# A change to a kernel

A Trainium2 kernel in Tile for eight cores. Each change is traced through the code before it is run; then its result is given, and at the end why.

## The inputs

From the reference program:

~~~python
kernel_name = 'mk_metaformer_d1_conv_nhwc256_r2_303303'
~~~

The reference program's inputs, by name, type and shape, before any split over the cores:

~~~text
x: bfloat16 [1, 64, 128, 128]
L0_conv_ln_w: bfloat16 [64, 128, 128]
L0_conv_ln_b: bfloat16 [64, 128, 128]
L0_conv_wq: bfloat16 [128, 64]
L0_conv_wk: bfloat16 [128, 64]
L0_conv_wv: bfloat16 [128, 64]
L0_conv_wb: bfloat16 [4, 64]
L0_conv_wg_w: bfloat16 [128, 64]
L0_conv_wg_b: bfloat16 [128]
L0_conv_wrep_w: bfloat16 [64, 128]
L0_conv_wrep_b: bfloat16 [64]
L0_ffn_Wg: bfloat16 [128, 8]
L0_ffn_bg: bfloat16 [8]
L0_ffn_W1: bfloat16 [8, 128, 512]
L0_ffn_b1: bfloat16 [8, 512]
L0_ffn_W2: bfloat16 [8, 512, 128]
L0_ffn_b2: bfloat16 [8, 128]
~~~

## The kernel

This version passes the check below.

~~~python
from contextlib import ExitStack
import concourse.bass as bass
import concourse.tile as tile
from concourse import mybir
from concourse.libnrt import PhysicalAddress, get_dma_mask_from_physical, logical_to_physical_core_id
from concourse.masks import make_identity
F32 = mybir.dt.float32
BF16 = mybir.dt.bfloat16
AF = mybir.ActivationFunctionType
ALU = mybir.AluOpType
AX = mybir.AxisListType
GROUPS = [list(range(8))]
NODE = 128
PSUM = bass.MemoryType.PSUM
def input_shard_spec():
    every = ("core_a", "core_b", "hbm")
    return {
        "x": (None, None, every, None),
        "L0_conv_ln_w": (None, every, None),
        "L0_conv_ln_b": (None, every, None),
    }
def kernel(tc, ins, outs):
    nc = tc.nc
    out = outs[0]
    V, S, T, G = nc.vector, nc.scalar, nc.tensor, nc.gpsimd
    def w(name):
        return ins["L0_" + name]
    with ExitStack() as es:
        const = es.enter_context(tc.tile_pool(name="const", bufs=1))
        work = es.enter_context(tc.tile_pool(name="work", bufs=2))
        es1 = es.enter_context(ExitStack())
        ps = {"a": es1.enter_context(tc.tile_pool(name="psA", bufs=3, space=PSUM)),
              "b": es1.enter_context(tc.tile_pool(name="psB", bufs=2, space=PSUM))}
        def bankA(shape, dt, name):
            return ps["a"].tile(shape, dt, name=name, tag="a")
        def bankB(shape, dt, name):
            return ps["b"].tile(shape, dt, name=name, tag="b")
        def bankY(shape, dt, name):
            return ps["y"].tile(shape, dt, name=name, tag="y")
        PE, ACT, DVE = mybir.EngineType.PE, mybir.EngineType.Activation, mybir.EngineType.DVE
        es.enter_context(tc.manual_schedule(engines={PE, ACT, DVE, mybir.EngineType.Pool}))
        ones = const.tile([128, 512], BF16, name="ones")
        V.memset(ones[:], 1.0)
        xs = const.tile([128, 8, 128], BF16, name="xs")
        lw = const.tile([128, 8, 128], BF16, name="lw")
        lb = const.tile([128, 8, 128], BF16, name="lb")
        for dst, src in ((xs, ins["x"][0]), (lw, w("conv_ln_w")), (lb, w("conv_ln_b"))):
            for ih in range(2):
                (nc.sync, nc.scalar)[ih].dma_start(out=dst[64 * ih:64 * ih + 64], in_=src[:, 8 * ih:8 * ih + 8, :])
            if dst is xs:
                S.preload_act_table_set("natural_log_exp_and_others")
        wn = const.tile([128, 4, 2, 64], BF16, name="wn")
        wb_n = const.tile([4, 2, 64], BF16, name="wb_n")
        wrep_n = const.tile([64, 128], BF16, name="wrep_n")
        gbr = const.tile([128, 128], BF16, name="gbr")
        rb16 = const.tile([128, 1], BF16, name="rb16")
        b1n = const.tile([32, 128], BF16, name="b1n")
        b2 = const.tile([8, 128], BF16, name="b2")
        Wg = const.tile([128, 8], BF16, name="Wg")
        bg = const.tile([1, 8], BF16, name="bg")
        W1 = const.tile([128, 8, 512], BF16, name="W1")
        W2 = const.tile([128, 8, 4, 128], BF16, name="W2")
        ident = const.tile([128, 128], BF16, name="ident")
        make_identity(nc, ident[:])
        V.memset(gbr[:], 0.0)
        for n, k in ((2, "wq"), (3, "wk"), (None, "wb"), (0, "wv"), (1, "wg_w")):
            G.dma_start(out=wb_n[:] if n is None else wn[:, n],
                        in_=w("conv_" + k)[:, :].unsqueeze(1).broadcast_to([4 if n is None else 128, 2, 64]))
        for ih in range(2):
            nc.sync.dma_start(out=gbr[64 * ih:64 * ih + 1, :], in_=w("conv_wg_b")[:].unsqueeze(0))
        for ih in range(2):
            nc.sync.dma_start(out=rb16[64 * ih:64 * ih + 64], in_=w("conv_wrep_b")[:].unsqueeze(1))
        nc.sync.dma_start(out=wrep_n[:], in_=w("conv_wrep_w")[:, :])
        nc.sync.dma_start(out=Wg[:], in_=w("ffn_Wg")[:, :])
        nc.sync.dma_start(out=bg[:], in_=w("ffn_bg")[:].unsqueeze(0))
        nc.sync.dma_start(out=b1n[:], in_=w("ffn_b1")[:, :].rearrange("e (c p) -> (e c) p", p=128))
        nc.sync.dma_start(out=b2[:], in_=w("ffn_b2")[:, :])
        onesf = const.tile([128, 128], F32, name="onesf")
        V.memset(onesf[:], 1.0)
        mhalf = const.tile([128, 4], F32, name="mhalf")
        V.memset(mhalf[:], -0.5)
        eps1 = const.tile([128, 1], F32, name="eps1")
        V.memset(eps1[:], 1e-6)
        eps2 = const.tile([128, 1], F32, name="eps2")
        V.memset(eps2[:], 1e-5)
        VT = const.tile([128, 16, 4, 33], BF16, name="VT")
        V.memset(VT[:, :, :, 32:33], 1.0)
        nms = const.tile([128, 8, 32], BF16, name="nms")
        V.memset(nms[:], 0.0)
        nmT = const.tile([128, 2, 128], BF16, name="nmT")
        V.memset(nmT[:], 0.0)
        dum = bankB([128, 512], F32, "dum")
        def busy(n, dst=dum[:], cols=512):
            for _ in range(n):
                T.matmul(dst, lhsT=ones[:, 0:128], rhs=ones[:, 0:cols], start=True, stop=True, skip_group_check=True)
        def stats(src, name):
            n = src.shape[1]
            st = work.tile([128, n, 6], F32, name=name + "st")
            mv = work.tile([128, n, 2], F32, name=name + "mv")
            for il in range(n):
                V.bn_stats(out=st[:, il, :], in_=src[:, il, :])
            for il in range(n):
                V.bn_aggr(out=mv[:, il, :], in_=st[:, il, :])
            return mv
        mv = stats(xs, "c")
        ln = work.tile([128, 8], F32, name="ln")
        ve = work.tile([128, 8], F32, name="ve")
        rs = work.tile([128, 8], F32, name="rs")
        wT = const.tile([128, 4, 128], BF16, name="wT")
        wr = const.tile([128, 4, 128], BF16, name="wr")
        wbT = const.tile([128, 4], BF16, name="wbT")
        S.activation(ln[:], mv[:, :, 1], AF.Ln, bias=eps1[:])
        S.activation(rs[:], ln[:], AF.Exp, scale=-0.5)
        busy(11)
        pT = bankB([128, 2, 128], BF16, "pT")
        for n in range(2):
            T.transpose(pT[:, n, :], wn[:, 2 + n, :, :].rearrange("o t c -> o (t c)"), ident[:])
        busy(3)
        pB = bankA([128, 4], BF16, "pB")
        T.transpose(pB[:], wb_n[:].rearrange("o t c -> o (t c)"), ident[0:4, 0:4])
        S.copy(wbT[:], pB[:])
        S.mul(wT[:, 2], pT[:, 0], float(32 ** -0.5))
        S.copy(wT[:, 3], pT[:, 1])
        y2b = work.tile([128, 8], F32, name="y2b")
        y2s = work.tile([128, 1], F32, name="y2s")
        V.tensor_scalar_add(ve[:], mv[:, :, 1], 1e-6)
        V.reciprocal(ve[:], ve[:])
        V.scalar_tensor_tensor(out=y2b[:], in0=ve[:], scalar=1.0, in1=mv[:, :, 1], op0=ALU.mult, op1=ALU.mult, accum_out=y2s[:])
        pv = bankA([16, 1], F32, "pv")
        T.matmul(pv[:], lhsT=onesf[:, 0:16], rhs=y2s[:], start=True, stop=True)
        vmsg = work.tile([16, 1], F32, name="vmsg")
        vall = work.tile([128, 1], F32, name="vall")
        bmsg = const.tile([16, 512], BF16, name="bmsg")
        Ball = const.tile([128, 512], BF16, name="Ball")
        BTall = const.tile([128, 4, 8, 16], BF16, name="BTall")
        yw = const.tile([128, 8, 128], BF16, name="yw")
        nmr = work.tile([128, 8], F32, name="nmr")
        V.scalar_tensor_tensor(out=nmr[:], in0=mv[:, :, 0], scalar=-1.0, in1=rs[:], op0=ALU.mult, op1=ALU.mult)
        pbt0 = bankA([128, 2, 512], F32, "pbt0")
        def bias_mm(src, at, ic):
            for il in range(4 * ic, 4 * ic + 4):
                for ih in range(2):
                    p = slice(64 * ih, 64 * ih + 64)
                    T.matmul(pbt0[:, ih, at + 4 * il:at + 4 * il + 4], lhsT=src[p, il, :], rhs=wbT[p, :], start=True, stop=True)
        for ic in range(2):
            bias_mm(lb, 32, ic)
        Cb = work.tile([128, 2, 32], F32, name="Cb")
        def yrow(il, eng=V):
            if eng is S:
                S.activation(yw[:, il, :], xs[:, il, :], AF.Identity, scale=rs[:, il:il + 1], bias=nmr[:, il:il + 1])
            else:
                eng.tensor_scalar(out=yw[:, il, :], in0=xs[:, il, :], scalar1=mv[:, il, 0:1],
                                  scalar2=rs[:, il:il + 1], op0=ALU.subtract, op1=ALU.mult)
        yrow(0)
        V.tensor_copy(vmsg[:], pv[:])
        yrow(1)
        yrow(3)
        yrow(2, S)
        S.copy(Cb[:], pbt0[:, :, 32:64])
        yrow(5, S)
        yrow(7, S)
        V.tensor_mul(yw[:, 0:4], yw[:, 0:4], lw[:, 0:4])
        yrow(4)
        yrow(6)
        BT = const.tile([128, 4, 16], BF16, name="BT")
        BT2 = const.tile([128, 4, 4, 4], BF16, name="BT2")
        btmsg = const.tile([128, 4, 16], BF16, name="btmsg")
        rg = const.tile([128, 1], F32, name="rg")
        Q = const.tile([128, 16, 128], BF16, name="Q")
        K = const.tile([128, 16, 128], BF16, name="K")
        th = const.tile([128, 16, 128], BF16, name="th")
        def flat(src, p, ic):
            return src[p, 4 * ic:4 * ic + 4, :].rearrange("p a b -> p (a b)")
        pq_ = {}
        def qkv(k):
            for n in range(2):
                if not k:
                    pq_[n] = bankA([128, 2, 512], F32, "pqk")
                for ih in range(2):
                    p = slice(64 * ih, 64 * ih + 64)
                    T.matmul(pq_[n][:, ih], lhsT=(wT, wr)[k][p, 2 + n, :], rhs=flat((lb, yw)[k], p, 0), start=not k, stop=bool(k))
        def qk_out(c, n, eng):
            eng((Q, K)[n][:, 4 * c:4 * c + 4, :].rearrange("p a b -> p (a b)"), pq_[n][:, c // 2])
        def gmm(dst, ih, ic):
            p = slice(64 * ih, 64 * ih + 64)
            T.matmul(dst, lhsT=ones[p, 0:128], rhs=gbr[p, :].unsqueeze(1).broadcast_to([64, 4, 128]),
                     start=True, stop=False, skip_group_check=True)
        def vgmm(dst, n, ih, ic, a):
            p = slice(64 * ih, 64 * ih + 64)
            T.matmul(dst[:, a, :], lhsT=lb[p, 4 * ic + a, :], rhs=wT[p, n, :], start=(n == 0), stop=False, skip_group_check=True)
            T.matmul(dst[:, a, :], lhsT=yw[p, 4 * ic + a, :], rhs=wr[p, n, :], start=False, stop=(a == 3 or n == 0),
                     skip_group_check=True)
        def values(ih, ic):
            pvv = bankB([128, 4, 128], F32, "pvv")
            for a in range(4):
                vgmm(pvv, 0, ih, ic, a)
            g = 4 * (2 * ih + ic)
            return lambda: S.copy(VT[:, g:g + 4, :, 0:32], pvv[:].rearrange("p a (h c) -> p a h c", h=4))
        def qk1(c, n):
            ih, ic = divmod(c, 2)
            p = slice(64 * ih, 64 * ih + 64)
            pq = bankB([128, 512], F32, "pq")
            T.matmul(pq[:], lhsT=wT[p, 2 + n, :], rhs=flat(lb, p, ic), start=True, stop=False)
            T.matmul(pq[:], lhsT=wr[p, 2 + n, :], rhs=flat(yw, p, ic), start=False, stop=True)
            return lambda: S.copy((Q, K)[n][:, 4 * c:4 * c + 4, :].rearrange("p a b -> p (a b)"), pq[:])
        def gates(ih, ic):
            g = 2 * ih + ic
            pgg = bankB([128, 4, 128], F32, "pgg")
            gmm(pgg[:], ih, ic)
            for a in range(4):
                vgmm(pgg, 1, ih, ic, a)
            def rest():
                S.activation(th[:, 4 * g:4 * g + 4], pgg[:], AF.Tanh, scale=0.5)
                gplus(g)
            return rest
        def gplus(g):
            rows = th[:, 4 * g:4 * g + 4].rearrange("p a c -> p (a c)")
            G.tensor_add(rows, rows, ones[:])
        order = (0, 2, 1, 3)
        s1t, s2t, PTt, ot_, o_ = {}, {}, {}, {}, {}
        def hrow(u, z):
            h = 2 * (u % 2) + z
            return h, slice(32 * h, 32 * h + 32)
        def scores(u1, u2, bias1=True, idle=0):
            todo = []
            if u1 is not None:
                s1t[u1] = bankA([128, 2, 4, 128], F32, "sc")
                todo.append((u1, s1t[u1], Q, K))
                busy(idle, s1t[u1][:, 0].rearrange("p a b -> p (a b)"))
            if u2 is not None:
                s2t[u2] = bankA([128, 2, 4, 128], F32, "sc")
                todo.append((u2, s2t[u2], K, Q))
            for a in range(4):
                for u, t, L, R in todo:
                    for z in range(2):
                        h, hp = hrow(u, z)
                        i = 4 * order[u // 2] + a
                        T.matmul(t[:, z, a, :], lhsT=L[hp, i, :], rhs=R[hp, i, :], start=(a == 0), stop=False,
                                 tile_position=(32 * h, 0), skip_group_check=True)
            if bias1:
                biases(u1, u2)
        def biases(u1, u2):
            for r in range(4):
                for z in range(2):
                    if u1 is not None:
                        h, hp = hrow(u1, z)
                        T.matmul(s1t[u1][:, z, :, 32 * r:32 * r + 32], lhsT=BTall[hp, r].rearrange("p q i -> p (q i)"),
                                 rhs=ident[hp, hp].unsqueeze(1).broadcast_to([32, 4, 32]), start=False, stop=True,
                                 tile_position=(32 * h, 0), skip_group_check=True)
                for z in range(2):
                    if u2 is not None:
                        h, hp = hrow(u2, z)
                        T.matmul(s2t[u2][:, z].rearrange("p a (q r i) -> p a q r i", r=4, i=4)[:, :, :, r, :],
                                 lhsT=Ball[hp, 128 * r:128 * r + 128],
                                 rhs=ident[hp, hp].rearrange("p (q i) -> p q i", i=4).unsqueeze(1).broadcast_to([32, 4, 8, 4]),
                                 start=False, stop=False, tile_position=(32 * h, 0), skip_group_check=True)
        wrepT = const.tile([128, 64], BF16, name="wrepT")
        b1T = const.tile([128, 32], F32, name="b1T")
        wrep_p = const.tile([64, 4, 32], BF16, name="wrep_p")
        with tc.collective(replica_groups=GROUPS, shared_outs=[vall[:], Ball[:], BTall[:]], sems=3) as cc:
            inc = cc.remote_dma_broadcast_einops(vall[:], vmsg[:], remote_sem=cc.sems[0], repeat="R p f -> S (R p) f")
            cc.wait_inc(cc.sems[0], inc, acquire=[vall[:]])
            sel8 = const.tile([128, 8], BF16, name="sel8")
            sel = const.tile([128, 8, 128], BF16, name="sel")
            G.tensor_add(sel8[:], ident[:, 0:8], ident[:, 32:40])
            for t in (64, 96):
                G.tensor_add(sel8[:], sel8[:], ident[:, t:t + 8])
            G.tensor_copy(sel[:], sel8[:].unsqueeze(2).broadcast_to([128, 8, 128]))
            G.tensor_copy(wrep_p[:], wrep_n[:].rearrange("o (c h) -> o h c", h=4))
            if True:
                V.tensor_mul(yw[:, 4:8], yw[:, 4:8], lw[:, 4:8])
                pT2 = bankB([128, 2, 128], BF16, "pT")
                for n in range(2):
                    T.transpose(pT2[:, n, :], wn[:, n, :, :].rearrange("o t c -> o (t c)"), ident[:])
                qkv(0)
                pg = bankB([128, 1], F32, "pg")
                T.matmul(pg[:], lhsT=onesf[:], rhs=vall[:], start=True, stop=True)
                S.activation(rg[:], pg[:], AF.Ln, scale=1.0 / (16 * 8192), bias=eps2[:])
                S.activation(rg[:], rg[:], AF.Exp, scale=-0.5)
                S.mul(wr[:, 2:4], wT[:, 2:4], rg[:])
                for ic in range(2):
                    bias_mm(yw, 0, ic)
                qkv(1)
                S.copy(wT[:, 0:2], pT2[:])
                S.mul(wr[:, 0:2], wT[:, 0:2], rg[:])
                V.scalar_tensor_tensor(out=BT[:].rearrange("p h (t i) -> p t i h", t=2),
                                       in0=pbt0[:, :, 0:32].rearrange("p t (i h) -> p t i h", h=4), scalar=rg[:],
                                       in1=Cb[:].rearrange("p t (i h) -> p t i h", h=4), op0=ALU.mult, op1=ALU.add)
                V.tensor_copy(BT2[:].rearrange("p r h i -> p h r i"), BT[:].rearrange("p h (r i) -> p h r i", i=4))
                pmv = bankB([128, 4, 16], F32, "pmv")
                for r in range(4):
                    for h in range(4):
                        T.matmul(pmv[32 * h:32 * h + 32, r, :], lhsT=ident[:, 32 * r:32 * r + 32], rhs=BT[:, h, :], start=True,
                                 stop=True, tile_position=(0, 32 * h), skip_group_check=True)
                V.tensor_copy(btmsg[:], pmv[:])
                qk_out(0, 0, S.copy)
                qk_out(0, 1, V.tensor_copy)
                inc2 = cc.remote_dma_broadcast_einops(BTall[:], btmsg[:], remote_sem=cc.sems[1], repeat="R p r i -> S p r R i")
                pbm = bankB([16, 4, 128], BF16, "pbm")
                for r in range(4):
                    T.transpose(pbm[:, r, :], BT2[:, r].rearrange("p h i -> p (h i)"), ident[:])
                last_bmsg = V.tensor_copy(bmsg[:], pbm[:].rearrange("p r k -> p (r k)"))
                inc = cc.remote_dma_broadcast_einops(Ball[:], bmsg[:], remote_sem=cc.sems[2], repeat="R (h i) f -> S (h R i) f",
                                                     sizes={"h": 4})
                qk_out(2, 0, S.copy)
                qk_out(2, 1, S.copy)
                S.preload_act_table_set("exp_and_others")
                scores(0, None, bias1=False, idle=2)
            cc.wait_inc(cc.sems[1], inc2, acquire=[BTall[:]])
            cc.wait_inc(cc.sems[2], inc, acquire=[Ball[:]])
        for e in range(0, 8, 2):
            for dst, src in ((W1, w("ffn_W1")[e:e + 2].rearrange("e d h -> d e h")),
                             (W2, w("ffn_W2")[e:e + 2].rearrange("e (c p) d -> p e c d", p=128))):
                d = nc.sync.dma_start(out=dst[:, e:e + 2], in_=src)
                tc.add_manual_dep(d.ins, last_bmsg.ins.name,
                                  mybir.DependencyInfo(mybir.DependencyClass.Sync, mybir.DependencyReason.DATA), reason="queue")
        rb = const.tile([128, 1], F32, name="rb")
        G.tensor_copy(rb[:], rb16[:])
        bg4 = const.tile([1, 4, 8], BF16, name="bg4")
        G.tensor_copy(bg4[:], bg[:].unsqueeze(1).broadcast_to([1, 4, 8]))
        t_all = const.tile([128, 8, 128], F32, name="t_all")
        tnT = const.tile([128, 8, 128], BF16, name="tnT")
        wd = const.tile([128, 8, 8], F32, name="wd")
        def mx(u):
            V.tensor_reduce(out=nms[:, u, 0:8].rearrange("p (z i) -> p z i", z=2), in_=s1t[u][:], axis=AX.X, op=ALU.max, negate=True)
        def neg(u):
            for q in range(4):
                p = slice(32 * q, 32 * q + 32)
                V.transpose(out=nmT[p, u % 2, p], in_=nms[p, u, :])
        def ex(u):
            for z in range(2):
                for a in range(4):
                    T.matmul(s2t[u][:, z, a, :], lhsT=sel[:, 4 * z + a, :], rhs=nmT[:, u % 2], start=False, stop=True,
                             skip_group_check=True)
            PTt[u] = work.tile([128, 2, 4, 128], BF16, name="PT")
            S.activation(PTt[u][:], s2t[u][:], AF.Exp)
        def pvmm(u):
            g = order[u // 2]
            po = bankB([128, 4, 2, 33], F32, "po")
            for a in range(4):
                for z in range(2):
                    T.matmul(po[:, a, z, :], lhsT=PTt[u][:, z, a, :], rhs=VT[:, 4 * g + a, hrow(u, z)[0], :], start=True, stop=True)
            return po
        def rzs(u, po):
            rz = work.tile([128, 4, 2], F32, name="rz")
            V.reciprocal(rz[:], po[:, :, :, 32])
            return rz
        def pvout(u, po, rz):
            g = order[u // 2]
            o1 = work.tile([128, 4, 2, 32], BF16, name="o1")
            V.tensor_tensor(out=o1[:], in0=po[:, :, :, 0:32], in1=rz[:].unsqueeze(3).broadcast_to([128, 4, 2, 32]), op=ALU.mult)
            if u % 2 == 0:
                o_[g] = work.tile([128, 4, 4, 32], BF16, name="o", bufs=3)
            hs = slice(2 * (u % 2), 2 * (u % 2) + 2)
            G.tensor_tensor(out=o_[g][:, :, hs, :], in0=o1[:],
                            in1=th[:, 4 * g:4 * g + 4, :].rearrange("p a (h c) -> p a h c", h=4)[:, :, hs, :], op=ALU.mult)
        def otr(*gs, eng=S.copy, bank=bankB):
            pt = bank([128, len(gs), 4, 128], BF16, "pt")
            ot = work.tile([128, len(gs), 4, 128], BF16, name=f"ot{len(gs)}")
            for n, g in enumerate(gs):
                for a in range(4):
                    T.transpose(pt[:, n, a, :], o_[g][:, a].rearrange("p h c -> p (h c)"), ident[:])
                ot_[g] = ot[:, n]
            return lambda: eng(ot[:], pt[:])
        def wrep(ic, bank=bankB, idle=0):
            pr = bank([128, 4, 128], F32, "pr")
            busy(idle, pr[:])
            for ih in range(2):
                T.matmul(pr[64 * ih:64 * ih + 64], lhsT=wrepT[:], rhs=ot_[2 * ih + ic], start=True, stop=True,
                         tile_position=(0, 64 * ih))
            V.scalar_tensor_tensor(out=t_all[:, 4 * ic:4 * ic + 4, :], in0=pr[:], scalar=rb[:],
                                   in1=xs[:, 4 * ic:4 * ic + 4, :], op0=ALU.add, op1=ALU.add)
        def rstd(mv):
            y = work.tile([128, 4], F32, name="ny")
            v = work.tile([128, 4], F32, name="nv")
            G.tensor_scalar_add(v[:], mv[:, :, 1], 1e-5)
            G.tensor_tensor(out=y[:], in0=v[:], in1=mhalf[:], op=ALU.pow)
            return y
        def norm(ic, mv, rs, act=()):
            tn = work.tile([128, 4, 128], BF16, name="tn")
            if act:
                nm = work.tile([128, 4], F32, name="nm")
                V.scalar_tensor_tensor(out=nm[:], in0=mv[:, :, 0], scalar=-1.0, in1=rs[:], op0=ALU.mult, op1=ALU.mult)
            for il in range(4):
                src = t_all[:, 4 * ic + il, :]
                if il in act:
                    S.activation(tn[:, il, :], src, AF.Identity, scale=rs[:, il:il + 1], bias=nm[:, il:il + 1])
                else:
                    V.tensor_scalar(out=tn[:, il, :], in0=src, scalar1=mv[:, il, 0:1], scalar2=rs[:, il:il + 1],
                                    op0=ALU.subtract, op1=ALU.mult)
            return tn
        def tokens(ic, tn, eng, pt=None):
            pt = pt or bankB([128, 4, 128], BF16, "ptn")
            for il in range(4):
                T.transpose(pt[:, il, :], tn[:, il, :], ident[:])
            eng(tnT[:, 4 * ic:4 * ic + 4], pt[:])
        def gate(ic):
            sl = slice(4 * ic, 4 * ic + 4)
            pl = bankB([128, 4, 8], F32, "pl")
            T.matmul(pl[:], lhsT=ones[0:1, 0:128], rhs=bg4[:], start=True, stop=False, skip_group_check=True)
            for il in range(4):
                T.matmul(pl[:, il, :], lhsT=tnT[:, 4 * ic + il, :], rhs=Wg[:], start=False, stop=(il == 3), skip_group_check=True)
            lg = work.tile([128, 4, 8], F32, name="lg")
            V.tensor_copy(lg[:], pl[:])
            mx8 = work.tile([128, 4, 8], F32, name="mx8")
            for il in range(4):
                V.max(out=mx8[:, il, :], in_=lg[:, il, :])
            ms = work.tile([128, 4], F32, name="ms")
            V.tensor_add(ms[:], mx8[:, :, 0], mx8[:, :, 1])
            dl = work.tile([128, 4, 8], F32, name="dl")
            V.scalar_tensor_tensor(out=dl[:], in0=ms[:].unsqueeze(2).broadcast_to([128, 4, 8]), scalar=-0.5, in1=lg[:],
                                   op0=ALU.mult, op1=ALU.add)
            mk = work.tile([128, 4, 8], F32, name="mk")
            V.tensor_tensor(out=mk[:], in0=lg[:], in1=mx8[:, :, 1:2].broadcast_to([128, 4, 8]), op=ALU.is_ge)
            V.tensor_scalar_mul(mk[:], mk[:], 0.5)
            def rest():
                S.activation(dl[:], dl[:], AF.Tanh)
                V.scalar_tensor_tensor(out=wd[:, sl], in0=dl[:], scalar=1.0, in1=mk[:], op0=ALU.add, op1=ALU.mult)
                wdb = work.tile([128, 4, 8], BF16, name="wdb")
                G.tensor_copy(wdb[:], wd[:, sl])
                return wdb
            return rest
        def wdt(wdb):
            pw = bankB([8, 4, 128], BF16, "pw")
            for il in range(4):
                T.transpose(pw[:, il, :], wdb[:, il, :], ident[:])
            wdT = work.tile([8, 4, 128], BF16, name="wdT")
            V.tensor_copy(wdT[:], pw[:])
            return wdT
        def addb2(ic, wdT):
            tsl = t_all[:, 4 * ic:4 * ic + 4, :]
            p2 = bankB([128, 4, 128], F32, "p2")
            for il in range(4):
                T.matmul(p2[:, il, :], lhsT=wdT[:, il, :], rhs=b2[:], start=True, stop=True)
            V.tensor_add(tsl, tsl, p2[:])
        res = const.tile([128, 8, 128], BF16, name="res")
        left = [8] * 8
        class Unit:
            def __init__(self, e, lo, n):
                self.e, self.lo, self.n, self.hs, self.py, self.hold = e, lo, n, [], None, False
            def add(self):
                for r in range(4):
                    b = self.lo + r
                    left[b] -= 1
                    V.scalar_tensor_tensor(out=t_all[:, b, :], in0=self.py[:, r, :], scalar=wd[:, b, self.e:self.e + 1],
                                           in1=t_all[:, b, :], op0=ALU.mult, op1=ALU.add)
            def up(self, c, idle=0):
                e, lo, n = self.e, self.lo, self.n
                ph = bankA([128, n, 128], F32, "ph")
                busy(idle, ph[:])
                for q in range(0, n, 4):
                    m = min(4, n - q)
                    T.matmul(ph[:, q:q + m], lhsT=W1[:, e, 128 * c:128 * c + 128], rhs=tnT[:, lo + q:lo + q + m],
                             start=True, stop=True)
                hh = work.tile([128, n, 128], BF16, name="hh", bufs=10)
                S.activation(hh[:], ph[:], AF.Gelu, bias=b1T[:, 4 * e + c:4 * e + c + 1])
                self.hs.append(hh)
            def down_all(self):
                e, lo, n = self.e, self.lo, self.n
                py = bankY([128, n, 128], F32, "py")
                for k in range(4):
                    for q in range(n):
                        T.matmul(py[:, q, :], lhsT=self.hs[k][:, q, :], rhs=W2[:, e, k, :], start=(k == 0 and q == 0),
                                 stop=(k == 3), skip_group_check=True)
                for q in range(n):
                    left[lo + q] -= 1
                    V.scalar_tensor_tensor(out=res[:, lo + q, :], in0=py[:, q, :], scalar=wd[:, lo + q, e:e + 1],
                                           in1=t_all[:, lo + q, :], op0=ALU.mult, op1=ALU.add)
            def down(self, c):
                e, n = self.e, self.n
                for q in range(n * c // 4, n * (c + 1) // 4):
                    if q % 4 == 0:
                        self.py = bankY([128, min(4, n - q), 128], F32, "py")
                    for k in range(4):
                        T.matmul(self.py[:, q % 4, :], lhsT=self.hs[k][:, q, :], rhs=W2[:, e, k, :], start=(k == 0), stop=(k == 3))
                    if q % 4 == 3 or q == n - 1:
                        if self.hold:
                            continue
                        for r in range(q - q % 4, q + 1):
                            b = self.lo + r
                            left[b] -= 1
                            V.scalar_tensor_tensor(out=(t_all if left[b] else res)[:, b, :], in0=self.py[:, r % 4, :],
                                                   scalar=wd[:, b, e:e + 1], in1=t_all[:, b, :], op0=ALU.mult, op1=ALU.add)
        pieces = ((0, 4), (4, 2), (6, 2))
        evs = [const.tile([128, 8, n * 128], BF16, name=f"every{lo}") for lo, n in pieces]
        def phys(logical, node):
            return logical_to_physical_core_id(logical, node, trn_type="TRN2")
        same = all(phys(c, 0) == phys(c, 1) for c in range(NODE))
        def arms(engine):
            for arm in tc.SwitchCoreId([engine], n=NODE if same else 4 * NODE):
                rank = arm.logical % 8
                node = arm.node_id_4 & 1
                cores = [phys((arm.logical - rank + r) % NODE, node) for r in range(8)]
                yield rank, PhysicalAddress.from_phys(cores[0]), [get_dma_mask_from_physical(c, cores[0]) for c in cores]
        def send(cc, *ks):
            for rank, to, masks in arms(mybir.EngineType.Pool):
                for k in ks:
                    lo, n = pieces[k]
                    cc.remote_dma(evs[k][:, rank, :], res[:, lo:lo + n].rearrange("p a b -> p (a b)"), remote_sem=cc.sems[k],
                                  pid=to.pnc, routing_id=to.rid, dma_engine_mask=masks[rank])
                for k in ks if rank == 0 else ():
                    cc.wait_inc(cc.sems[k], sum(bin(m).count("1") for m in masks), acquire=[evs[k][:]])
        def write(cc, *ks):
            for rank, _, masks in arms(mybir.EngineType.SP):
                for k in ks if rank == 0 else ():
                    lo, n = pieces[k]
                    for ih in range(2):
                        dst = out[0].rearrange("c (r h i) j -> h c r i j", r=8, h=2)[ih][:, :, lo:lo + n, :]
                        nc.sync.dma_start(out=dst, in_=evs[k][64 * ih:64 * ih + 64].rearrange("p r (i j) -> p r i j", i=n))
        with tc.collective(replica_groups=GROUPS, shared_outs=[e[:] for e in evs], sems=3) as cc:
            if True:
                biases(0, None)
                mx(0)
                neg(0)
                scores(1, 0)
                values(0, 0)()
                def small():
                    pWb = bankB([128, 96], BF16, "pWb")
                    T.transpose(pWb[:, 0:64], wrep_p[:].rearrange("o h c -> o (h c)"), ident[0:64, 0:64])
                    T.transpose(pWb[:, 64:96], b1n[:], ident[0:32, 0:32])
                    def rest():
                        S.mul(wrepT[:], pWb[:, 0:64], 0.5)
                        S.copy(b1T[:], pWb[:, 64:96])
                    return rest
                later = ((lambda: gates(0, 0), lambda: gates(1, 0)), (lambda: values(1, 0), lambda: qk1(1, 0)), (lambda: qk1(1, 1), lambda: gates(0, 1)),
                         (lambda: values(0, 1), lambda: qk1(3, 0)), (lambda: qk1(3, 1), lambda: otr(0), small),
                         (lambda: otr(2), lambda: gates(1, 1)), (lambda: values(1, 1),), ())
                for u in range(8):
                    if u:
                        scores(u + 1 if u < 7 else None, u)
                    ex(u)
                    if u:
                        po = pvmm(u - 1)
                    if u < 7:
                        mx(u + 1)
                    if u == 6:
                        wrep(0, bankA)
                    if u and u < 6:
                        rz = rzs(u - 1, po)
                    if u == 6:
                        mv0 = stats(t_all[:, 0:4, :], "t")
                        rs0 = rstd(mv0)
                    if u < 7:
                        neg(u + 1)
                    if u == 7:
                        tn0 = norm(0, mv0, rs0)
                    if u > 5:
                        rz = rzs(u - 1, po)
                    if u:
                        pvout(u - 1, po, rz)
                    for f in later[u]:
                        f()()
                    if u == 6:
                        keep = bankA([128, 512], F32, "keep")
                        busy(5, keep[:])
                busy(4, keep[:])
                S.preload_act_table_set("gelu_and_others")
                po = pvmm(7)
                ptn = bankA([128, 4, 128], BF16, "ptn")
                tokens(0, tn0, V.tensor_copy, ptn)
                otr(1)()
                pvout(7, po, rzs(7, po))
                es1.close()
                ps.update({t: es.enter_context(tc.tile_pool(name="ps" + n, bufs=2, space=PSUM))
                           for t, n in (("a", "H"), ("b", "M"), ("y", "Y"))})
                units = [Unit(e, 0, 4) for e in range(3)] + [Unit(e, 0, 8) for e in range(3, 8)]
                units += [Unit(e, 4, 4) for e in range(2)] + [Unit(2, 4, 2), Unit(2, 6, 2)]
                last = units[-1]
                units[0].hold = True
                for k, u in enumerate(units):
                    for c in range(4):
                        u.up(c)
                        if k:
                            units[k - 1].down(c)
                        if (k, c) == (0, 1):
                            keep = bankB([128, 512], F32, "keep")
                            busy(1, keep[:])
                            ot3 = otr(3, eng=V.tensor_copy)
                            ot3()
                        if (k, c) == (0, 3):
                            wrep(1)
                            mv1 = stats(t_all[:, 4:8, :], "t")
                            rs1 = rstd(mv1)
                            rest = gate(0)
                        if (k, c) == (1, 2):
                            tn1 = norm(1, mv1, rs1)
                        if (k, c) == (1, 3):
                            wdb = rest()
                        if (k, c) == (4, 1):
                            wdT = wdt(wdb)
                        if (k, c) == (2, 2):
                            tokens(1, tn1, V.tensor_copy)
                            units[0].add()
                        if (k, c) == (4, 3):
                            addb2(0, wdT)
                        if (k, c) == (3, 0):
                            rest = gate(1)
                        if (k, c) == (3, 3):
                            wdb1 = rest()
                        if (k, c) == (9, 0):
                            wdT = wdt(wdb1)
                        if (k, c) == (9, 2):
                            addb2(1, wdT)
                    if u is units[-4]:
                        send(cc, 0)
                        write(cc, 0)
                send(cc, 1)
                last.down_all()
                send(cc, 2)
                write(cc, 1, 2)
~~~

## The check

Each version is built for the chip and then run in the instruction-level simulator with its race detector on. The run must end, and the outputs must be finite and agree with the reference within bounds. A version can fail by a data race, a semaphore race, a deadlock, NaN or inf, wrong values, a read of memory that it has not written, or a refusal by the build. The simulator fills memory that was never written with NaN and refuses most reads of bytes that still belong to an earlier tile. Tile gives a tile its slot at its first write; tiles of one tag take their slots in the order in which the code first writes them, while other ready work may be reordered; a deadlock over slots is found when the kernel is built.

## Change 1, to the kernel above

~~~diff
--- before.py
+++ after.py
@@ -512,8 +512,10 @@
                 biases(0, None)
                 mx(0)
                 neg(0)
-                scores(1, 0)
+                scores(1, 0, bias1=False)
                 values(0, 0)()
+                gates(0, 0)()
+                biases(1, 0)
                 def small():
                     pWb = bankB([128, 96], BF16, "pWb")
                     T.transpose(pWb[:, 0:64], wrep_p[:].rearrange("o h c -> o (h c)"), ident[0:64, 0:64])
@@ -522,12 +524,16 @@
                         S.mul(wrepT[:], pWb[:, 0:64], 0.5)
                         S.copy(b1T[:], pWb[:, 64:96])
                     return rest
-                later = ((lambda: gates(0, 0), lambda: gates(1, 0)), (lambda: values(1, 0), lambda: qk1(1, 0)), (lambda: qk1(1, 1), lambda: gates(0, 1)),
-                         (lambda: values(0, 1), lambda: qk1(3, 0)), (lambda: qk1(3, 1), lambda: otr(0), small),
-                         (lambda: otr(2), lambda: gates(1, 1)), (lambda: values(1, 1),), ())
+                def no():
+                    return lambda: None
+                pre = (no, lambda: qk1(1, 0), lambda: gates(1, 0), lambda: qk1(3, 1), lambda: values(0, 1), lambda: otr(2),
+                       small, no)
+                post = (lambda: values(1, 0), lambda: qk1(1, 1), lambda: qk1(3, 0), lambda: gates(0, 1), lambda: otr(0),
+                        lambda: gates(1, 1), lambda: values(1, 1), no)
                 for u in range(8):
                     if u:
                         scores(u + 1 if u < 7 else None, u)
+                    pre[u]()()
                     ex(u)
                     if u:
                         po = pvmm(u - 1)
@@ -548,8 +554,7 @@
                         rz = rzs(u - 1, po)
                     if u:
                         pvout(u - 1, po, rz)
-                    for f in later[u]:
-                        f()()
+                    post[u]()()
                     if u == 6:
                         keep = bankA([128, 512], F32, "keep")
                         busy(5, keep[:])
~~~

### Trace

**1. The diff, hunk by hunk.**
- Hunk 1: `scores(1, 0)` becomes `scores(1, 0, bias1=False)`. `gates(0, 0)()` (one tag "b" tile, `th` rows 0:4) moves ahead of the loop, and `biases(1, 0)` follows it (PSUM of `s1t[1]` and `s2t[0]`).
- Hunk 2: `later` is replaced by `no`, `pre` and `post`, eight entries each. `pre[u]()()` runs between `scores` and `ex`. Tag "b" tiles and writes to `Q`, `K`, `VT`, `th`, `ot_`, `wrepT` and `b1T` move.
- Hunk 3: the loop over `later[u]` becomes `post[u]()()`.

**2. Argument order of the deferred bias.** `scores(u1, u2, ...)` with (1, 0) sets `s1t[1]` and `s2t[0]`, and its skipped tail is `if bias1: biases(u1, u2)`. The added `biases(1, 0)` passes the same pair. `ex(0)` needs `s2t[0]` biased, and `mx(1)` at u=0 needs `s1t[1]` biased. Both come after the call, so no bias is lost or doubled. At u≥1 `scores` keeps the default `bias1=True`.

**3. Does something between the scores and the bias destroy the partial sums?** Each z plane of a score tile is 4·128 fp32, or 2 KiB, which is one bank. `start=(a == 0)` clears that bank once, and the bias matmuls use `start=False`. In between, `values(0, 0)` and `gates(0, 0)` write only their own tag "b" tiles. The Trainium skill's PSUM page says a first matmul clears bits only in the bank that holds its output, so the `start=True` in `vgmm` and `gmm` leaves the score banks alone. The sums survive the delay. The same holds for each `pre[u]`, which runs while `s2t[u]` waits for the `start=False` selector matmuls of `ex`.

**4. Callables and indices.** `no()` returns `lambda: None`, so `no()()` is None. `values`, `qk1`, `gates`, `otr` and `small` each return a callable, and `small` is defined above the tuple. `pre` holds no, qk1(1,0), gates(1,0), qk1(3,1), values(0,1), otr(2), small, no: eight. `post` holds values(1,0), qk1(1,1), qk1(3,0), gates(0,1), otr(0), gates(1,1), values(1,1), no: eight. With the two calls ahead of the loop, that makes four gates, four values, four qk1, otr(0), otr(2) and small. Nothing was dropped.

**5. Are `Q` and `K` written before `scores` reads them?** `order = (0, 2, 1, 3)`, so u 0–1 uses g 0, u 2–3 g 2, u 4–5 g 1 and u 6–7 g 3.
- g 0 and g 2 come from `qk_out(0, …)` and `qk_out(2, …)` in the first collective.
- g 1 is first read by `scores(4, 3)` at u=3. `qk1(1, 0)` is pre at u=1 and `qk1(1, 1)` is post at u=1.
- g 3 is first read by `scores(6, 5)` at u=5. `qk1(3, 0)` is post at u=2 and `qk1(3, 1)` is pre at u=3.

Every writer stands earlier in the code.

**6. Is `VT` written before `pvmm`?**
- g 0: `values(0, 0)` before the loop; `pvmm(0)` at u=1.
- g 2: post at u=0; `pvmm(2)` at u=3.
- g 1: pre at u=4; `pvmm(4)` at u=5.
- g 3: post at u=6; `pvmm(6)` at u=7.

The last has the least room, yet u=6's post precedes all of u=7.

**7. Is `th` written before `pvout`?**
- g 0: before the loop; `pvout(0)` at u=1.
- g 2: pre at u=2; `pvout(2)` at u=3.
- g 1: post at u=3; `pvout(4)` at u=5.
- g 3: post at u=5; `pvout(6)` at u=7.

`gplus` and the multiply in `pvout` both run on Pool, over the same partition rows, and `gplus` is issued first. The data dependence is one Tile tracks.

**8. `otr` and `small`.** `otr(0)` at post u=4 needs `pvout(0)` and `pvout(1)`, issued at u=1 and u=2. `otr(2)` at pre u=5 needs `pvout(2)` and `pvout(3)`, issued at u=3 and u=4. `wrep(0, bankA)` at u=6 reads `wrepT`, `ot_[0]` and `ot_[2]`. Could `small`, moved from u=4 to u=6, come too late? `pre[6]` runs before `ex(6)`, and `wrep` follows `mx(7)`, so `wrepT` is ready. `b1T` is first read by `up`, after the loop.

**9. Tag "b" slots, two of one bank, with engines in code order.** A deadlock needs a tile whose first write comes no later in code than the last access of the tile it replaces.
- Ahead of the loop: `pvv` and `pgg`, each followed at once by its ScalarE read.
- u=1: pre `pq`, copied at once; `po` for u 0, read by `rzs` and `pvout`; post `pq`. Between `pvmm` and `pvout` no tag "b" tile is made.
- u=5: `pt` of otr(2), copied; `po`; `pgg`.
- u=6: `pWb`, read by both ScalarE ops; `po`; `wrep` goes to `bankA`; `pvv` after `pvout`.
- u=7: `po` only.

At most one older tile is live when a new one is written, and at the places listed all its readers stand earlier in code. No cycle forms there.

**10. Tag "a" slots, three of two banks.** Ahead of the loop `s1t[0]`, `s1t[1]` and `s2t[0]` fill all three. `scores(2, 1)` at u=1 needs two: `s1t[0]` ended at `mx(0)` and `s2t[0]` at `ex(0)`. At u=6, `s1t[7]` and `s2t[6]` are live with `pr` third, then `keep` takes a slot freed by `mx(7)` or `ex(6)`. Moving `biases(1, 0)` adds no tile, and it is issued before `mx(1)` and `ex(0)`.

**11. SBUF rotation.** Tag "o" has three slots. `o_[3]` is first written at u=7 and reuses `o_[0]`, whose last reader is `otr(0)` at u=4. The `ot1` tiles for g 0 and g 2 fill two slots, both finished by `wrep(0)` at u=6, and `otr(1)` comes after the loop. `PT` slots free through `pvmm(u-1)`, whose place is unchanged.

**12. Engine legality and tables.** No new operand form appears. PSUM is read only by ScalarE and VectorE, and Pool's `gplus` reads SBUF. The Tanh of the early `gates(0, 0)` follows `preload_act_table_set("exp_and_others")`; the Trainium skill's ScalarE page lists tanh in that set beside exp, so the load suits it.

**13. Bank collisions and row tiles.** The deferred biases use `tile_position=(32 * h, 0)` with the same h per bank as the scores. The mix of row tiles within a bank therefore does not change. ScalarE's reads of tag "b" tiles are in other banks than the open score tiles, and Tile orders the accesses within a tile.

**14. Weighing.** The change reorders whole pieces without losing any. The riskiest moved access is `wrep(0, bankA)` reading `wrepT` at u=6, closed by `pre[u]()()` standing before `ex(u)` in the same trip. Next comes `pvmm(6)` on `VT` g 3, closed by `post[6]`. No fault was found, and the forecast is a pass.

Verdict before the run: it passes the check (chance of passing: 93 in 100).

### Result

The version passed the check.

## Why change 1 passed

A near version read memory that it had not written, or went out of bounds:

~~~text
concourse.bass_interp.WorkerFailure: Worker process crashed during simulation: 1 (exit code 1), 2 (exit code 1), 3 (exit code 1), 4 (exit code 1), 5 (exit code 1), 6 (exit code 1), 7 (exit code 1), 8 (exit code 1)
Worker 1 raised RuntimeError: Attempt to read data for sbuf tensor wrepT_265 (id: 54) accessed memory that's uninitialized
(The other workers' errors are in this exception's `raised`, and on stderr.)
~~~

From that version to this one:

~~~diff
--- before.py
+++ after.py
@@ -528,7 +528,7 @@
                     return lambda: None
                 pre = (no, lambda: qk1(1, 0), lambda: gates(1, 0), lambda: qk1(3, 1), lambda: values(0, 1), lambda: otr(2),
-                       lambda: values(1, 1), no)
+                       small, no)
                 post = (lambda: values(1, 0), lambda: qk1(1, 1), lambda: qk1(3, 0), lambda: gates(0, 1), lambda: otr(0),
-                        lambda: gates(1, 1), small, no)
+                        lambda: gates(1, 1), lambda: values(1, 1), no)
                 for u in range(8):
                     if u:
~~~

The place most easily broken is `wrepT`. Its only writer is `S.mul(wrepT[:], pWb[:, 0:64], 0.5)` in the closure that `small` returns, and its first reader is `wrep(0, bankA)` at u=6, through `lhsT=wrepT[:]`. The change moves `small` from the u=4 entry of `later` to u=6, the same trip as that read, so only the place inside the trip decides.

In the passing version `small` is entry 6 of `pre`. `pre[u]()()` stands before `ex(u)`, hence before `if u == 6: wrep(0, bankA)`, and the write precedes the read in code.

The near version has `lambda: values(1, 1)` at that entry and `small` at entry 6 of `post`. `post[u]()()` runs after `wrep`, so the matmul reads a tile with no earlier write. Its message names this: `wrepT_265` "accessed memory that's uninitialized". Swapping the two entries back is the whole difference.

`values(1, 1)`, now in `post[6]`, still precedes `pvmm(6)` at u=7. The deciding rule comes from the code and the message: a read has a data dependence only on a write traced earlier.

On a chip. No chip run of this version is shown, and a pass in the simulator leaves that open.

The trace in hindsight. The forecast was right. Step 8 decided it: it asked whether `small` at u=6 comes too late and closed it with `pre[6]` before `wrep`; step 14 named the same access as the riskiest.

Step 9's "At most one older tile is live when a new one is written" holds on a recount of every trip: at u=4, for example, `po` of `pvmm(3)` has its last reader in `pvout(3, po, rz)`, and `otr(0)` writes the next tag "b" tile only after that.

The result settles the doubts about slots in steps 9 to 11 for this build.

To carry over. When a table of deferred calls is split into one list run before and one run after a loop body, find for each entry the first reader of what it writes, and check, where that reader is in the same trip, that the writer's list runs ahead of it.
